# A change to a kernel

A Trainium2 kernel in Tile for eight cores. Each change is traced through the code before it is run; then its result is given, and at the end why.

## The inputs

From the reference program:

~~~python
kernel_name = 'mk_cond_resid_d2_seqx_r4_114e7a'
~~~

The reference program's inputs, by name, type and shape, before any split over the cores:

~~~text
x: bfloat16 [2, 1024, 256]
cond_1024: bfloat16 [2, 256]
mask_Bx1x1xS_ff0: bfloat16 [2, 1, 1, 1024]
L0_cond_Wx: bfloat16 [256, 1024]
L0_cond_Wh: bfloat16 [256, 1024]
L0_cond_b: bfloat16 [1024]
L1_cond_c_attn_w: bfloat16 [256, 768]
L1_cond_c_attn_b: bfloat16 [768]
L1_cond_c_proj_w: bfloat16 [256, 256]
L1_cond_c_proj_b: bfloat16 [256]
L1_cond_uk_w: bfloat16 [256, 256]
L1_cond_uk_b: bfloat16 [256]
L1_cond_uv_w: bfloat16 [256, 256]
L1_cond_uv_b: bfloat16 [256]
~~~

## The kernel

This version passes the check below. Lines that stand in the diff are not repeated here, as marked.

~~~python
from concourse import mybir, bass
from concourse.masks import make_identity
F32 = mybir.dt.float32
BF16 = mybir.dt.bfloat16
ACT = mybir.ActivationFunctionType
ALU = mybir.AluOpType
AX = mybir.AxisListType
L = 8
W = 18
NS = 128 // L
NJ = NS + 1
# ... lines 12 to 17 stand in the diff
    return {}
def kernel(tc, ins, outs):
    nc = tc.nc
    out = outs[0]
    pid = nc.partition_id()
    with tc.sbuf_pool(name="const", bufs=1) as const, tc.sbuf_pool(name="work", bufs=3) as work, tc.psum_pool(name="mi", bufs=2) as mi:
        x = ins["x"]
        xown = const.tile([128, 2, 256], BF16, name="xown")
        xpre = const.tile([PRE, 2, 256], BF16, name="xpre")
        wx = const.tile([128, 2, 1024], BF16, name="wx")
        wh = const.tile([128, 2, 1024], BF16, name="wh")
        rows8 = const.tile([8, 128], BF16, name="rows8")
        cond = const.tile([2, 256], BF16, name="cond")
# ... lines 31 to 44 stand in the diff
        make_identity(nc, ident[:])
        tab = const.tile([128, 2, 8], F32, name="tab")
        nc.vector.memset(tab[:, 0], 1e30)
        nc.vector.memset(tab[:, 1], 0.0)
        nc.vector.memset(tab[:, 0, 0:1], -100.0)
        nc.vector.memset(tab[:, 1, 0:1], 1.0)
        sel = const.tile([128, 2], F32, name="sel")
        nc.vector.tensor_copy(sel[:], tab[:, :, bass.ds(pid, 1)].rearrange("p a o -> p (a o)"))
        xT = const.tile([128, 2, 2, WIN], BF16, name="xT")
        condT = const.tile([128, 2, 2], BF16, name="condT")
        cond2T = const.tile([128, 2, 2], BF16, name="cond2T")
        bias = const.tile([128, 4, 2], F32, name="bias")
        xp = const.tile([128, 8, 2, WIN], BF16, name="xp")
        with tc.psum_pool(name="tp", bufs=1) as tp, tc.psum_pool(name="xps", bufs=4) as xps:
            wm = mi.tile([128, 512], F32, name="wm", tag="mi")
            for _ in range(4):
                nc.tensor.matmul(wm[:], lhsT=ones[:, 0:128], rhs=ones[:], start=True, stop=True)
            for k in range(2):
                p1 = tp.tile([128, 2, WIN], BF16, name=f"p1{k}")
                for b in range(2):
                    nc.tensor.transpose(p1[:, b, :PRE], xpre[:, b, k * 128:(k + 1) * 128], ident[:PRE, :PRE])
                for b in range(2):
                    nc.tensor.transpose(p1[:, b, PRE:], xown[:, b, k * 128:(k + 1) * 128], ident[:])
                if k == 0:
                    nc.vector.tensor_copy(xT[:, k], p1[:])
                else:
                    nc.scalar.copy(xT[:, k], p1[:])
            p2 = mi.tile([128, 8], BF16, name="p2", tag="mi")
            nc.tensor.transpose(p2[:], rows8[:], ident[:8, :8])
            for q in range(4):
                c = GCOL[q] // 128
                nc.vector.tensor_scalar(bias[:, q], p2[:, c:c + 2], GSC[q], None, op0=ALU.mult)
            for q in range(4):
                for hh in range(2):
                    pz = xps.tile([128, 2 * WIN], F32, name="pz")
                    c = GCOL[q] + hh * 128
                    for k in range(2):
                        nc.tensor.matmul(pz[:], lhsT=wx[:, k, c:c + 128], rhs=xT[:, k].rearrange("p b w -> p (b w)"), start=(k == 0), stop=(k == 1))
                    dst = xp[:, q * 2 + hh].rearrange("p b w -> p (b w)")
                    if hh == 0:
                        nc.vector.tensor_scalar(dst, pz[:], GSC[q], bias[:, q, hh:hh + 1], op0=ALU.mult, op1=ALU.add)
                    else:
                        nc.scalar.activation(dst, pz[:], ACT.Identity, scale=GSC[q], bias=bias[:, q, hh:hh + 1])
                if q == 1:
                    nc.vector.tensor_scalar(xp[:, 2:4, :, 0:PRE], xp[:, 2:4, :, 0:PRE], sel[:, 0:1], None, op0=ALU.min)
            nc.vector.tensor_scalar(xp[:, 4:8, :, 0:PRE], xp[:, 4:8, :, 0:PRE], sel[:, 0:1], None, op0=ALU.min)
            p4 = mi.tile([128, 2, 2], BF16, name="p4", tag="mi")
            for k in range(2):
                nc.tensor.transpose(p4[:, k], cond[:, k * 128:(k + 1) * 128], ident[:2, :2])
            nc.vector.tensor_scalar(cond2T[:], p4[:], 2.0, None, op0=ALU.mult)
# ... lines 95 to 142 stand in the diff
                            nc.vector.scalar_tensor_tensor(gn[:, 0], g[:, 3], 1.0, g[:, 1], op0=ALU.add, op1=ALU.mult)
                        else:
                            uv = work.tile([128, 2, 2 * NJ], F32, name=f"uv{b}")
# ... lines 146 to 176 stand in the diff
            nc.gpsimd.memset(caprow[:], 1e30)
            nc.gpsimd.memset(caprow[:, :, 16:17], 0.0)
            bv = const.tile([1, 2, 32], BF16, name="bv")
            nc.sync.dma_start(out=bv[:, 0], in_=ab[bass.ds(pid * 32 + 512, 32)].rearrange("(o f) -> o f", o=1))
            nc.sync.dma_start(out=bv[:, 1], in_=ins["L1_cond_uv_b"][bass.ds(pid * 32, 32)].rearrange("(o f) -> o f", o=1))
            ukb = const.tile([1, 32], BF16, name="ukb")
            nc.sync.dma_start(out=ukb[:], in_=ins["L1_cond_uk_b"][bass.ds(pid * 32, 32)].rearrange("(o f) -> o f", o=1))
            ukrow = const.tile([1, 2, 2, 32], BF16, name="ukrow")
            nc.gpsimd.memset(ukrow[:], 0.0)
            nc.gpsimd.memset(ukrow[:, :, :, 16:17], 4.0)
            for b in range(2):
                nc.gpsimd.tensor_copy(ukrow[:, b, :, 0:16], ukb[:].rearrange("o (h d) -> o h d", h=2))
            ukv = const.tile([32, 2, 256], BF16, name="ukv")
            nc.sync.dma_start(out=ukv[:, 0], in_=ins["L1_cond_uk_w"][bass.ds(pid * 32, 32), :])
            nc.sync.dma_start(out=ukv[:, 1], in_=ins["L1_cond_uv_w"][bass.ds(pid * 32, 32), :])
            mrow = const.tile([1, 2, 1024], BF16, name="mrow")
            nc.sync.dma_start(out=mrow[:], in_=ins["mask_Bx1x1xS_ff0"][:, 0, 0, :].rearrange("(o b) s -> o b s", o=1))
            wp = const.tile([128, 2, 256], BF16, name="wp")
            for h in range(2):
# ... lines 196 to 215 stand in the diff
                nc.gpsimd.memset(hmask[32 * pp:32 * pp + 32, pp:pp + 1], 0.25)
            hm32 = const.tile([32, 2], F32, name="hm32")
            nc.gpsimd.memset(hm32[:], -0.25)
            nc.gpsimd.affine_select(hm32[:, 0:1], hm32[:, 0:1], pattern=[[0, 1]], compare_op=ALU.is_ge, fill=0.0, base=15, channel_multiplier=-1)
            nc.gpsimd.affine_select(hm32[:, 1:2], hm32[:, 1:2], pattern=[[0, 1]], compare_op=ALU.is_ge, fill=0.0, base=-16, channel_multiplier=1)
            Qm = [const.tile([128, 512], BF16, name=f"Qm{hf}") for hf in range(2)]
            Kz = [[const.tile([128, 512], BF16, name=f"Kz{hf}{g}") for g in range(4)] for hf in range(2)]
            for hf in range(2):
                for g in range(4):
                    nc.gpsimd.memset(Kz[hf][g][:], 0.0)
            Va = const.tile([128, 2, 8, 2, 17], BF16, name="Va")
            nc.gpsimd.memset(Va[:], 1.0)
            vimg = const.tile([128, 2, 2, 17], F32, name="vimg")
            nc.gpsimd.memset(vimg[:], 1.0)
            kimgc = const.tile([128, 4], BF16, name="kimgc")
            pt = mi.tile([128, 2, 2, 32], BF16, name="pt", tag="mi")
            for i in range(2):
                for k in range(2):
                    nc.tensor.transpose(pt[:, i, k], ukv[:, i, k * 128:(k + 1) * 128], ident[:32, :32])
            ukv_T = const.tile([128, 2, 2, 32], BF16, name="ukvT")
            nc.vector.tensor_copy(ukv_T[:], pt[:])
            ukT, uvT = ukv_T[:, 0], ukv_T[:, 1]
            ukp = const.tile([128, 2, 2, 128], BF16, name="ukp")
            nc.gpsimd.memset(ukp[:], 0.0)
            for b in range(2):
                nc.gpsimd.tensor_copy(ukp[:, :, b, 64 * b:64 * b + 64].rearrange("p k (h e) -> p k h e", h=2)[:, :, :, 0:16], ukT.rearrange("p k (h d) -> p k h d", h=2))
            pk = mi.tile([128, 1], F32, name="pk", tag="mi")
            nc.tensor.matmul(pk[:], lhsT=ukrow[:].rearrange("o b h e -> o (b h e)"), rhs=ones[0:1, 0:1], start=True, stop=True, skip_group_check=True)
            for b in range(2):
                for k in range(2):
                    nc.tensor.matmul(pk[:], lhsT=ukp[:, k, b], rhs=condT[:, k, b:b + 1], start=False, stop=True, skip_group_check=True)
            nc.vector.tensor_scalar(kimgc[:], hmask[:], pk[:, 0:1], None, op0=ALU.mult)
            pv = mi.tile([128, 2, 2, 16], F32, name="pv", tag="mi")
            for b in range(2):
                for k in range(2):
                    nc.tensor.matmul(pv[:, b], lhsT=condT[:, k, b:b + 1].to_broadcast([128, 128]), rhs=uvT[:, k], start=(k == 0 and b == 0), stop=False, skip_group_check=True)
                nc.tensor.matmul(pv[:, b], lhsT=ones[0:1, 0:128], rhs=bv[:, 1], start=False, stop=True, skip_group_check=True)
            nc.vector.tensor_copy(vimg[:, :, :, 0:16], pv[:])
            wqT = const.tile([32, 2, 128], BF16, name="wqT")
            pw = mi.tile([32, 2, 128], BF16, name="pw", tag="mi")
            for k in range(2):
                nc.tensor.transpose(pw[:, k], wraw[:, k, 0], ident[:])
            nc.vector.tensor_copy(wqT[:], pw[:])
            p32 = mi.tile([32, 2], F32, name="p32", tag="mi")
            for k in range(2):
                nc.tensor.matmul(p32[:], lhsT=ukT[:, k], rhs=condT[:, k], start=(k == 0), stop=True, skip_group_check=True)
            nc.tensor.matmul(p32[:], lhsT=ukb[:], rhs=ones[0:1, 0:2], start=False, stop=True, skip_group_check=True)
            Z = const.tile([32, 4, 32], BF16, name="Z")
            nc.gpsimd.memset(Z[:], 0.0)
            for b in range(2):
                nc.vector.tensor_scalar(Z[:, 2 * b:2 * b + 2, 16], hm32[:], p32[:, b:b + 1], None, op0=ALU.mult)
            pzq = mi.tile([128, 2, 4, 32], F32, name="pzq", tag="mi")
# ... lines 268 to 318 stand in the diff
                def scores(n, kt):
                    hf, b = n // 2, n % 2
                    q0, q1 = 4 * hf, 4 * hf + 4
                    lo = max(kt, q0)
                    w = 128 * (q1 - lo)
                    pst = stp.tile([128, 2, 512], F32, name="pst", tag="st")
                    for h in range(2):
# ... lines 326 to 344 stand in the diff
                    nc.vector.tensor_tensor(tot[:], tot0s[n][:], O[:, :, :, 0:17], op=ALU.add)
                    rec = work.tile([128, 4, 2, 1], F32, name="rec")
                    nc.vector.reciprocal(rec[:], tot[:, :, :, 16:17])
# ... lines 348 to 415 stand in the diff
~~~

## The check

Each version is built for the chip and then run in the instruction-level simulator with its race detector on. The run must end, and the outputs must be finite and agree with the reference within bounds. A version can fail by a data race, a semaphore race, a deadlock, NaN or inf, wrong values, a read of memory that it has not written, or a refusal by the build. The simulator fills memory that was never written with NaN and refuses most reads of bytes that still belong to an earlier tile. Tile gives a tile its slot at its first write; tiles of one tag take their slots in the order in which the code first writes them, while other ready work may be reordered; a deadlock over slots is found when the kernel is built. The race detector takes semaphore waits and drains, with what follows from them, as order. Queue order serves between TensorE's matmuls and transposes, except in the row-tile case below; on another engine it does not order a compute instruction's write after an earlier compute instruction's read, whatever the distance. It also counts as data races, when nothing orders them, two engines on one PSUM bank and 32-partition quadrant, reads included; two matmuls from different row tiles of one tiling mode into one bank and quadrant; and two Pool instructions in which different Q7 cores both read or both write the same 16 partitions, the cores being counted from each operand's start partition. A wait on an engine's compute instruction covers its earlier compute instructions. Most reads of SBUF or PSUM bytes last written under another tensor's name are refused, padding included.

## Change 1, to the kernel above

~~~diff
--- before.py
+++ after.py
@@ -12,6 +12,8 @@
 WIN = 128 + L + W
 PRE = L + W
 GCOL = [768, 256, 0, 512]
+ENG = mybir.EngineType
+PIECES = [(0, 6), (6, 8)]
 GSC = [4.0, 2.0, 2.0, 2.0]
 RG = [list(range(8))]
 def input_shard_spec():
@@ -31,14 +33,14 @@
         wxd = ins["L0_cond_Wx"][:, :].rearrange("(k p) (q c) -> p k q c", p=128, q=4)
         wxs = wx[:].rearrange("p k (q c) -> p k q c", q=4)
         nc.sync.dma_start(out=xown[:], in_=x[:, bass.ds(pid * 128, 128), :].rearrange("b t d -> t b d"))
-        nc.scalar.dma_start(out=xpre[:], in_=x[:, bass.ds(((pid + 7) % 8) * 128 + 128 - PRE, PRE), :].rearrange("b t d -> t b d"))
         for k in range(2):
             nc.scalar.dma_start(out=wxs[:, k, 1::2], in_=wxd[:, k, 1::2])
+        nc.sync.dma_start(out=xpre[:], in_=x[:, bass.ds(((pid + 7) % 8) * 128 + 128 - PRE, PRE), :].rearrange("b t d -> t b d"))
+        for k in range(2):
+            nc.scalar.dma_start(out=wxs[:, k, 0::2], in_=wxd[:, k, 0::2])
         nc.sync.dma_start(out=rows8[:], in_=ins["L0_cond_b"][:].rearrange("(q p) -> q p", p=128))
-        for k in range(2):
-            nc.sync.dma_start(out=wxs[:, k, 0::2], in_=wxd[:, k, 0::2])
+        nc.sync.dma_start(out=wh[:], in_=ins["L0_cond_Wh"][:, :].rearrange("(k p) f -> p k f", p=128))
         nc.sync.dma_start(out=cond[:], in_=ins["cond_1024"][:, :])
-        nc.sync.dma_start(out=wh[:], in_=ins["L0_cond_Wh"][:, :].rearrange("(k p) f -> p k f", p=128))
         ones = const.tile([128, 512], BF16, name="ones")
         nc.vector.memset(ones[:], 1.0)
         ident = const.tile([128, 128], BF16, name="ident")
@@ -95,48 +97,41 @@
             nc.vector.tensor_copy(condT[:], p4[:])
             nc.vector.tensor_scalar(wh[:, :, 768:], wh[:, :, 768:], 2.0, None, op0=ALU.mult)
         hb = const.tile([128, 2, 2, WIN + 1], BF16, name="hb")
-        mine = const.tile([128, 2, 2, 128], BF16, name="mine")
-        every = const.tile([128, 8, 2, 2, 128], BF16, name="every")
+        mine = [const.tile([128, 2, 2, hi - lo, NS], BF16, name=f"mine{p}") for p, (lo, hi) in enumerate(PIECES)]
+        every = const.tile([128, 8, 2, 2, L, NS], BF16, name="every")
+        ev = every[:].rearrange("p r k b i j -> p r k b (i j)")
         aTa = [const.tile([128, 8, 128], BF16, name=f"aTa{p}") for p in range(4)]
+        p3 = mi.tile([128, 8, 2], F32, name="p3", tag="mi")
         with tc.collective(replica_groups=RG, shared_outs=[every[:]] + [a[:] for a in aTa], sems=6) as cc:
-            with tc.psum_pool(name="z", bufs=1) as zp:
+            with tc.psum_pool(name="z", bufs=1) as zp, tc.manual_schedule(engines={ENG.PE, ENG.Activation, ENG.DVE}):
                 G = [work.tile([128, 5, 2 * NJ], F32, name=f"G{b}") for b in range(2)]
+                zts = [None, None]
+                def start(s, b):
+                    zts[b] = [zp.tile([128, 4, NJ], F32, name=f"zgf{b}"), zp.tile([128, 2, NJ], F32, name=f"zi{b}"), zp.tile([128, 2, NJ], F32, name=f"zo{b}")]
+                    for t, lo, n in ((0, 0, 4), (1, 4, 2), (2, 6, 2)):
+                        nc.tensor.matmul(zts[b][t][:], lhsT=ident[:], rhs=xp[:, lo:lo + n, b, s:s + L * NS + 1:L], start=True, stop=True, skip_group_check=True)
+                def gate(s, b, q):
+                    zt = zts[b]
+                    z, r = [(zt[0], 0), (zt[0], 2), (zt[1], 0), (zt[2], 0)][q]
+                    for hh in range(2):
+                        c = GCOL[q] + hh * 128
+                        for k in range(2):
+                            nc.tensor.matmul(z[:, r + hh], lhsT=wh[:, k, c:c + 128], rhs=hb[:, k, b, s:s + L * NS + 1:L], start=False, stop=True, skip_group_check=True)
+                for b in range(2):
+                    start(0, b)
                 for s in range(W + L):
-                    if s == 1:
-                        p3 = mi.tile([128, 8, 2], F32, name="p3", tag="mi")
-                        for q in range(4):
-                            for hh in range(2):
-                                c = GCOL[q] + hh * 128
-                                for k in range(2):
-                                    nc.tensor.matmul(p3[:, q * 2 + hh], lhsT=wh[:, k, c:c + 128], rhs=cond2T[:, k], start=(q + hh + k == 0), stop=True, skip_group_check=True)
-                        nc.vector.scalar_tensor_tensor(xp[:, :, :, PRE], p3[:], sel[:, 1:2], xp[:, :, :, PRE], op0=ALU.mult, op1=ALU.add)
-                    zts = []
-                    for b in range(2):
-                        zt = [zp.tile([128, 4, NJ], F32, name=f"zgf{b}"), zp.tile([128, 2, NJ], F32, name=f"zi{b}"), zp.tile([128, 2, NJ], F32, name=f"zo{b}")]
-                        zts.append(zt)
-                        for t, lo, n in ((0, 0, 4), (1, 4, 2), (2, 6, 2)):
-                            nc.tensor.matmul(zt[t][:], lhsT=ident[:], rhs=xp[:, lo:lo + n, b, s:s + L * NS + 1:L], start=True, stop=True, skip_group_check=True)
-                    def gate(b, q):
-                        zt = zts[b]
-                        zs = [(zt[0], 0), (zt[0], 2), (zt[1], 0), (zt[2], 0)]
-                        for hh in range(2):
-                            c = GCOL[q] + hh * 128
-                            for k in range(2):
-                                nc.tensor.matmul(zs[q][0][:, zs[q][1] + hh], lhsT=wh[:, k, c:c + 128], rhs=hb[:, k, b, s:s + L * NS + 1:L],
-                                                 start=False, stop=True, skip_group_check=True)
                     if s > 0:
                         for b in range(2):
                             for q in range(3):
-                                gate(b, q)
+                                gate(s, b, q)
                         for b in range(2):
-                            gate(b, 3)
+                            gate(s, b, 3)
                     keep = s in (W - 1, W + L - 1)
-                    gns = []
+                    gns, ths = [], []
                     for b in range(2):
-                        zt = zts[b]
                         g = G[b]
-                        nc.scalar.activation(g[:, 1:3], zt[0][:].rearrange("p (q h) j -> p q (h j)", q=2), ACT.Tanh, scale=0.25)
-                        nc.scalar.activation(g[:, 3], zt[1][:].rearrange("p h j -> p (h j)"), ACT.Tanh, scale=0.25)
+                        nc.scalar.activation(g[:, 1:3], zts[b][0][:].rearrange("p (q h) j -> p q (h j)", q=2), ACT.Tanh, scale=0.25)
+                        nc.scalar.activation(g[:, 3], zts[b][1][:].rearrange("p h j -> p (h j)"), ACT.Tanh, scale=0.25)
                         gn = work.tile([128, 5, 2 * NJ], F32, name=f"Gs{b}" if keep else f"G{b}", bufs=2 if keep else 3)
                         gns.append(gn)
                         if s == 0:
@@ -146,31 +141,43 @@
                             nc.vector.scalar_tensor_tensor(uv[:], g[:, 2:4], 1.0, g[:, 0:2], op0=ALU.add, op1=ALU.mult)
                             nc.vector.scalar_tensor_tensor(gn[:, 0], uv[:, 0], 0.5, uv[:, 1], op0=ALU.mult, op1=ALU.add)
                     for b in range(2):
-                        zt = zts[b]
-                        g = G[b]
-                        nc.scalar.activation(g[:, 4], zt[2][:].rearrange("p h j -> p (h j)"), ACT.Tanh, scale=0.25)
+                        nc.scalar.activation(G[b][:, 4], zts[b][2][:].rearrange("p h j -> p (h j)"), ACT.Tanh, scale=0.25)
+                    for b in range(2):
                         th = work.tile([128, 2, NJ], F32, name=f"th{b}")
                         nc.scalar.activation(th[:].rearrange("p h j -> p (h j)"), gns[b][:, 0], ACT.Tanh, scale=0.5)
-                        nc.vector.scalar_tensor_tensor(hb[:, :, b, s + 1:s + 2 + L * NS:L], g[:, 4].rearrange("p (h j) -> p h j", h=2), 1.0, th[:], op0=ALU.add, op1=ALU.mult)
+                        nc.vector.scalar_tensor_tensor(hb[:, :, b, s + 1:s + 2 + L * NS:L], G[b][:, 4].rearrange("p (h j) -> p h j", h=2), 1.0, th[:], op0=ALU.add, op1=ALU.mult)
                         G[b] = gns[b]
+                    if s == 0:
+                        for q in range(4):
+                            for hh in range(2):
+                                c = GCOL[q] + hh * 128
+                                for k in range(2):
+                                    nc.tensor.matmul(p3[:, q * 2 + hh], lhsT=wh[:, k, c:c + 128], rhs=cond2T[:, k], start=(q + hh + k == 0), stop=True, skip_group_check=True)
+                        nc.vector.scalar_tensor_tensor(xp[:, :, :, PRE], p3[:], sel[:, 1:2], xp[:, :, :, PRE], op0=ALU.mult, op1=ALU.add)
+                    if s + 1 < W + L:
+                        for b in range(2):
+                            start(s + 1, b)
                     if s >= W:
                         i = s - W
+                        p = [n for n, (lo, hi) in enumerate(PIECES) if lo <= i < hi][0]
+                        lo, hi = PIECES[p]
                         for b in range(2):
-                            nc.vector.scalar_tensor_tensor(mine[:, :, b, i::L], hb[:, :, b, PRE + 1 + i::L], 0.5, xT[:, :, b, PRE + i::L], op0=ALU.mult, op1=ALU.add)
-                inc = cc.remote_dma_broadcast_einops(every[:].rearrange("p r k b t -> p r (k b t)"), mine[:].rearrange("p k b t -> p (k b t)"), remote_sem=cc.sems[0], repeat="R p f -> S p R f")
-                cc.wait_inc(cc.sems[0], inc, acquire=[every[:]])
+                            nc.vector.scalar_tensor_tensor(mine[p][:, :, b, i - lo], hb[:, :, b, PRE + 1 + i::L], 0.5, xT[:, :, b, PRE + i::L], op0=ALU.mult, op1=ALU.add)
+                        if i == hi - 1:
+                            inc = cc.remote_dma_broadcast_einops(every[:, :, :, :, lo:hi].rearrange("p r k b i j -> p r (k b) (i j)"), mine[p][:].rearrange("p k b i j -> p (k b) (i j)"),
+                                                                 remote_sem=cc.sems[p], repeat="R p f i -> S p R f i")
+                            cc.wait_inc(cc.sems[p], inc, acquire=[every[:, :, :, :, lo:hi]])
             aw = ins["L1_cond_c_attn_w"][:, :].rearrange("(k p) (i c) -> p k i c", p=128, i=3)
             ab = ins["L1_cond_c_attn_b"][:]
             wraw = const.tile([128, 2, 3, 32], BF16, name="wraw")
             for k in range(2):
                 nc.sync.dma_start(out=wraw[:, k], in_=aw[:, k, :, bass.ds(pid * 32, 32)])
-            qkrow = const.tile([1, 2, 2, 2, 32], BF16, name="qkrow")
+            qkrow = const.tile([1, 2, 2, 32], BF16, name="qkrow")
             nc.gpsimd.memset(qkrow[:], 0.0)
-            nc.gpsimd.memset(qkrow[:, 0, :, :, 17:18], 4.0)
-            nc.gpsimd.memset(qkrow[:, 1, :, :, 16:17], 4.0)
+            nc.gpsimd.memset(qkrow[:, 0, :, 17:18], 4.0)
+            nc.gpsimd.memset(qkrow[:, 1, :, 16:17], 4.0)
             for i in range(2):
-                for b in range(2):
-                    nc.sync.dma_start(out=qkrow[:, i, b, :, 0:16], in_=ab[bass.ds(pid * 32 + 256 * i, 32)].rearrange("(o h d) -> o h d", o=1, h=2))
+                nc.sync.dma_start(out=qkrow[:, i, :, 0:16], in_=ab[bass.ds(pid * 32 + 256 * i, 32)].rearrange("(o h d) -> o h d", o=1, h=2))
             bqc = const.tile([32, 1], BF16, name="bqc")
             nc.sync.dma_start(out=bqc[:], in_=ab[bass.ds(pid * 32, 32)].rearrange("(p o) -> p o", o=1))
             caprow = const.tile([1, 4, 32], BF16, name="caprow")
@@ -196,20 +203,23 @@
                 nc.sync.dma_start(out=wp[:, h], in_=ins["L1_cond_c_proj_w"][:, :].rearrange("(r h d) f -> h r d f", h=2, d=16)[h])
             bp = const.tile([1, 256], BF16, name="bp")
             nc.sync.dma_start(out=bp[:], in_=ins["L1_cond_c_proj_b"][:].rearrange("(o f) -> o f", o=1))
-            wq = const.tile([128, 2, 2, 128], BF16, name="wq")
-            wk = const.tile([128, 2, 2, 128], BF16, name="wk")
-            nc.gpsimd.memset(wq[:], 0.0)
-            nc.gpsimd.memset(wk[:], 0.0)
-            for b in range(2):
-                for t, i in ((wk, 1), (wq, 0)):
-                    nc.gpsimd.tensor_copy(t[:, :, b, 64 * b:64 * b + 64].rearrange("p k (h e) -> p k h e", h=2)[:, :, :, 0:16], wraw[:, :, i].rearrange("p k (h d) -> p k h d", h=2))
-            cm = const.tile([128, 128], BF16, name="cm")
-            nc.gpsimd.memset(cm[:], 0.0)
-            nc.gpsimd.affine_select(cm[:], cm[:], pattern=[[1, 128]], compare_op=ALU.is_ge, fill=-30000.0, base=0, channel_multiplier=-1)
-            hot = const.tile([1, 2, 4, 32], BF16, name="hot")
+            wqk = const.tile([128, 2, 2, 128], BF16, name="wqk")
+            nc.gpsimd.memset(wqk[:], 0.0)
+            for b in range(2):
+                for i in range(2):
+                    nc.gpsimd.tensor_copy(wqk[:, :, b, 64 * i:64 * i + 64].rearrange("p k (h e) -> p k h e", h=2)[:, :, :, 0:16], wraw[:, :, i].rearrange("p k (h d) -> p k h d", h=2))
+            tok = const.tile([128, 2, 128], BF16, name="tok")
+            nc.gpsimd.iota(tok[:, 0], pattern=[[1, 8], [8, 16]], base=0, channel_multiplier=0, allow_small_or_imprecise_dtypes=True)
+            nc.gpsimd.iota(tok[:, 1], pattern=[[1, 128]], base=0, channel_multiplier=0, allow_small_or_imprecise_dtypes=True)
+            ptk = mi.tile([128, 128], BF16, name="ptk", tag="mi")
+            nc.tensor.transpose(ptk[:], tok[:, 0], ident[:])
+            tokp = const.tile([128, 1], F32, name="tokp")
+            nc.vector.tensor_copy(tokp[:], ptk[:, 0:1])
+            cm = const.tile([128, 2, 128], BF16, name="cm")
+            nc.vector.tensor_scalar(cm[:], tok[:], tokp[:, 0:1], -30000.0, op0=ALU.is_lt, op1=ALU.mult)
+            hot = const.tile([1, 4, 32], BF16, name="hot")
             nc.gpsimd.memset(hot[:], 0.0)
-            for b in range(2):
-                nc.gpsimd.memset(hot[:, b, 2 * b:2 * b + 2, 17:18], 1.0)
+            nc.gpsimd.memset(hot[:, 2:4, 17:18], 1.0)
             hmask = const.tile([128, 4], F32, name="hmask")
             nc.gpsimd.memset(hmask[:], 0.0)
             for pp in range(4):
@@ -268,51 +278,61 @@
             for k in range(2):
                 nc.tensor.matmul(pzq[:, k], lhsT=wqT[:, k], rhs=Z[:], start=(k == 0), stop=True, skip_group_check=True)
             for b in range(2):
-                nc.vector.tensor_copy(wq[:, :, b, 64 * b:64 * b + 64].rearrange("p k (h e) -> p k h e", h=2)[:, :, :, 16], pzq[:, :, 2 * b:2 * b + 2, 16])
+                nc.vector.tensor_copy(wqk[:, :, b, 0:64].rearrange("p k (h e) -> p k h e", h=2)[:, :, :, 16], pzq[:, :, 2 * b:2 * b + 2, 16])
             pb = mi.tile([128, 4], F32, name="pb", tag="mi")
-            nc.tensor.matmul(pb[:, 0:1], lhsT=qkrow[:, 0].rearrange("o b h e -> o (b h e)"), rhs=ones[0:1, 0:1], start=True, stop=True, skip_group_check=True)
-            nc.tensor.matmul(pb[:, 0:1], lhsT=Z[:].rearrange("p g e -> p (g e)"), rhs=bqc[:], start=False, stop=True, skip_group_check=True)
-            nc.tensor.matmul(pb[:, 1:2], lhsT=qkrow[:, 1].rearrange("o b h e -> o (b h e)"), rhs=ones[0:1, 0:1], start=False, stop=True, skip_group_check=True)
+            nc.tensor.matmul(pb[:, 0:2], lhsT=qkrow[:].rearrange("o i h e -> o (i h e)"), rhs=ones[0:1, 0:2], start=True, stop=True, skip_group_check=True)
             nc.tensor.matmul(pb[:, 2:3], lhsT=caprow[:].rearrange("o g e -> o (g e)"), rhs=ones[0:1, 0:1], start=False, stop=True, skip_group_check=True)
+            for b in range(2):
+                nc.tensor.matmul(pb[0:64, b:b + 1], lhsT=Z[:, 2 * b:2 * b + 2].rearrange("p g e -> p (g e)"), rhs=bqc[:], start=False, stop=True, skip_group_check=True)
             qkb = const.tile([128, 3], F32, name="qkb")
             nc.vector.tensor_copy(qkb[:], pb[:, 0:3])
-            nc.vector.tensor_scalar(qkb[:, 1:2], qkb[:, 1:2], 0.25, None, op0=ALU.mult)
+            nc.vector.tensor_scalar(qkb[64:128, 0:2], qkb[64:128, 0:2], 0.25, None, op0=ALU.mult)
+            bpf = const.tile([128, 256], F32, name="bpf")
+            pbp = mi.tile([128, 256], F32, name="pbp", tag="mi")
+            nc.tensor.matmul(pbp[:], lhsT=ones[0:1, 0:128], rhs=bp[:], start=True, stop=True)
+            nc.vector.tensor_copy(bpf[:], pbp[:])
+            xnat = const.tile([128, 4, 2, 128], BF16, name="xnat")
             pimg = const.tile([128, 4, 4, 2], F32, name="pimg")
             with tc.psum_pool(name="st", bufs=2, reuse_waits="tile") as stp, tc.psum_pool(name="op", bufs=2, reuse_waits="tile") as op:
-                def keys(hf):
-                    pK = mi.tile([128, 4, 128], F32, name="pK", tag="mi")
-                    for b in range(2):
-                        nc.tensor.matmul(pK[:].rearrange("p r t -> p (r t)"), lhsT=hot[:, b].rearrange("o g e -> o (g e)"), rhs=mrow[:, b, 512 * hf:512 * hf + 512], start=(b == 0), stop=True, skip_group_check=True)
-                    for b in range(2):
+                pqk = {}
+                def qk(hf, b):
+                    t = pqk[hf, b] = mi.tile([128, 4, 128], F32, name="pqk", tag="mi")
+                    nc.tensor.matmul(t[:].rearrange("p r t -> p (r t)"), lhsT=hot[:].rearrange("o g e -> o (g e)"),
+                                     rhs=mrow[:, b, 512 * hf:512 * hf + 512].rearrange("o (r j i) -> o r i j", r=4, i=L), start=True, stop=True, skip_group_check=True)
+                    for k in range(2):
+                        nc.tensor.matmul(t[:], lhsT=wqk[:, k, b], rhs=ev[:, 4 * hf:4 * hf + 4, k, b], start=False, stop=True, skip_group_check=True)
+                def key_rows(hf, b, h, eng, lo=0, hi=512):
+                    g = 2 * b + h
+                    dst, src, bb = Kz[hf][g][32 * g:32 * g + 32, lo:hi], pqk[hf, b][64 + 32 * h:96 + 32 * h].rearrange("p r t -> p (r t)")[:, lo:hi], qkb[64 + 32 * h:96 + 32 * h, b:b + 1]
+                    if eng is nc.scalar:
+                        nc.scalar.activation(dst, src, ACT.Identity, scale=0.25, bias=bb)
+                    else:
+                        nc.vector.tensor_scalar(dst, src, 0.25, bb, op0=ALU.mult, op1=ALU.add)
+                def query_rows(hf, b):
+                    dst, src = Qm[hf][64 * b:64 * b + 64, :], pqk[hf, b][0:64].rearrange("p r t -> p (r t)")
+                    if (hf, b) == (1, 1):
+                        dst = dst.rearrange("p (r j i) -> p r j i", r=4, i=L)
+                        src = src.rearrange("p (r i j) -> p r j i", r=4, i=L)
+                    nc.vector.tensor_scalar(dst, src, qkb[0:64, b:b + 1], qkb[0:64, 2:3], op0=ALU.add, op1=ALU.min)
+                pvv = op.tile([128, 2, 8, 2, 16], F32, name="pvv", tag="O")
+                def values(b):
+                    if b == 0:
+                        nc.tensor.matmul(pvv[:].rearrange("p b t h d -> p (b t) (h d)"), lhsT=ones[0:1, 0:128], rhs=bv[:, 0:1].to_broadcast([1, 16, 32]), start=True, stop=True, skip_group_check=True)
+                    for t in range(8):
                         for k in range(2):
-                            nc.tensor.matmul(pK[:], lhsT=wk[:, k, b], rhs=every[:, 4 * hf:4 * hf + 4, k, b], start=False, stop=True, skip_group_check=True)
-                    for g in range(4):
-                        dst, src, bb = Kz[hf][g][32 * g:32 * g + 32], pK[32 * g:32 * g + 32].rearrange("p r t -> p (r t)"), qkb[32 * g:32 * g + 32, 1:2]
-                        if hf == 0 and g < 2:
-                            nc.scalar.activation(dst, src, ACT.Identity, scale=0.25, bias=bb)
-                        else:
-                            nc.vector.tensor_scalar(dst, src, 0.25, bb, op0=ALU.mult, op1=ALU.add)
-                def queries(hf):
-                    pQ = mi.tile([128, 4, 128], F32, name="pQ", tag="mi")
-                    for b in range(2):
-                        for k in range(2):
-                            nc.tensor.matmul(pQ[:], lhsT=wq[:, k, b], rhs=every[:, 4 * hf:4 * hf + 4, k, b], start=(b + k == 0), stop=True, skip_group_check=True)
-                    nc.vector.tensor_scalar(Qm[hf][:], pQ[:].rearrange("p r t -> p (r t)"), qkb[:, 0:1], qkb[:, 2:3], op0=ALU.add, op1=ALU.min)
-                def values():
-                    pvv = op.tile([128, 2, 8, 2, 16], F32, name="pvv", tag="O")
-                    nc.tensor.matmul(pvv[:].rearrange("p b t h d -> p (b t) (h d)"), lhsT=ones[0:1, 0:128], rhs=bv[:, 0:1].to_broadcast([1, 16, 32]), start=True, stop=True, skip_group_check=True)
-                    for b in range(2):
-                        for t in range(8):
-                            for k in range(2):
-                                nc.tensor.matmul(pvv[:, b, t].rearrange("p h d -> p (h d)"), lhsT=every[:, t, k, b], rhs=wraw[:, k, 2], start=False, stop=True, skip_group_check=True)
-                        nc.vector.tensor_copy(Va[:, b, :, :, 0:16], pvv[:, b])
-                Ot, tot0s, obs = {}, {}, {}
+                            nc.tensor.matmul(pvv[:, b, t].rearrange("p h d -> p (h d)"), lhsT=ev[:, t, k, b], rhs=wraw[:, k, 2], start=False, stop=True, skip_group_check=True)
+                def value_rows(b):
+                    nc.vector.tensor_copy(Va[:, b, :, :, 0:16], pvv[:, b])
+                Ot, tot0s, obs, PTs, atts = {}, {}, {}, {}, {}
                 def begin(n):
                     hf, b = n // 2, n % 2
                     O = Ot[n] = op.tile([128, 512], F32, name="O")
                     psi = O[:, 256:264].rearrange("p (r h) -> p r h", h=2)
                     for r in range(4):
                         nc.tensor.matmul(psi[:, r], lhsT=Qm[hf][:, 128 * r:128 * r + 128], rhs=kimgc[:, 2 * b:2 * b + 2], start=(r == 0), stop=True, skip_group_check=True)
+                def image(n):
+                    b = n % 2
+                    psi = Ot[n][:, 256:264].rearrange("p (r h) -> p r h", h=2)
                     nc.scalar.activation(pimg[:, n], psi, ACT.Exp)
                     tot0 = tot0s[n] = work.tile([128, 4, 2, 17], F32, name="tot0")
                     nc.gpsimd.tensor_tensor(tot0[:], pimg[:, n].unsqueeze(3).to_broadcast([128, 4, 2, 17]), vimg[:, b].unsqueeze(1).to_broadcast([128, 4, 2, 17]), op=ALU.mult)
@@ -326,19 +346,17 @@
                         kz = Kz[kt // 4][2 * b + h][:, 128 * (kt % 4):128 * (kt % 4) + 128]
                         nc.tensor.matmul(pst[:, h, 0:w], lhsT=kz, rhs=Qm[hf][:, 128 * (lo - q0):512], start=True, stop=kt < q0, skip_group_check=True)
                         if kt >= q0:
-                            nc.tensor.matmul(pst[:, h, 0:128], lhsT=ident[:], rhs=cm[:], start=False, stop=True, skip_group_check=True)
-                    PT = work.tile([128, 2, 512], BF16, name="PT", bufs=4)
+                            nc.tensor.matmul(pst[:, h, 0:128], lhsT=ident[:], rhs=cm[:, 1 if n == 3 else 0], start=False, stop=True, skip_group_check=True)
+                    PT = PTs[n, kt] = work.tile([128, 2, 512], BF16, name="PT", bufs=4)
                     nc.scalar.activation(PT[:, :, 0:w], pst[:, :, 0:w], ACT.Exp)
-                    return PT
-                def pv_mm(n, kt, PT):
+                def weigh(n, kt):
                     hf, b = n // 2, n % 2
                     q0, q1 = 4 * hf, 4 * hf + 4
                     lo = max(kt, q0)
                     O = Ot[n][:, 0:256].rearrange("p (r h e) -> p r h e", r=4, h=2)
                     for h in range(2):
                         for qt in range(lo, q1):
-                            nc.tensor.matmul(O[:, qt - q0, h, 0:17], lhsT=PT[:, h, 128 * (qt - lo):128 * (qt - lo) + 128], rhs=Va[:, b, kt, h], start=(kt + h == 0 and qt == lo), stop=True, skip_group_check=True)
-                atts = {}
+                            nc.tensor.matmul(O[:, qt - q0, h, 0:17], lhsT=PTs[n, kt][:, h, 128 * (qt - lo):128 * (qt - lo) + 128], rhs=Va[:, b, kt, h], start=False, stop=True, skip_group_check=True)
                 def normalise(n):
                     O = Ot[n][:, 0:256].rearrange("p (r h e) -> p r h e", r=4, h=2)
                     tot = work.tile([128, 4, 2, 17], F32, name="tot")
@@ -348,68 +366,82 @@
                     att = atts[n] = work.tile([128, 4, 2, 16], BF16, name="att")
                     nc.vector.tensor_tensor(att[:], tot[:, :, :, 0:16], rec[:].to_broadcast([128, 4, 2, 16]), op=ALU.mult)
                 def send(n):
-                    pa = mi.tile([128, 128], BF16, name="pa", tag="mi")
-                    nc.tensor.transpose(pa[:], atts[n][:].rearrange("p a h d -> p (a h d)"), ident[:])
+                    pa = Ot[n][:, 272:400]
+                    nc.tensor.matmul(pa, lhsT=atts[n][:].rearrange("p a h d -> p (a h d)"), rhs=ident[:], start=False, stop=True, skip_group_check=True)
                     aT = work.tile([128, 128], BF16, name="aT")
-                    nc.vector.tensor_copy(aT[:], pa[:])
+                    nc.vector.tensor_copy(aT[:], pa)
                     inc = cc.remote_dma_broadcast_einops(aTa[n][:], aT[:], remote_sem=cc.sems[2 + n], repeat="R (x d) t -> S (R d) x t", sizes={"x": 8})
                     cc.wait_inc(cc.sems[2 + n], inc, acquire=[aTa[n][:]])
-                def residual(n, i, po):
+                def residual(n, i, po, start):
                     hf, b = n // 2, n % 2
                     for k in range(2):
-                        nc.tensor.matmul(po[:, 128 * k:128 * k + 128], lhsT=every[:, 4 * hf + i, k, b], rhs=ident[:], start=False, stop=True, skip_group_check=True)
+                        lhsT = xnat[:, i, k] if n == 3 else ev[:, 4 * hf + i, k, b]
+                        nc.tensor.matmul(po[:, 128 * k:128 * k + 128], lhsT=lhsT, rhs=ident[:], start=start and k == 0, stop=True, skip_group_check=True)
                 def proj(n, i, po):
                     for k in range(2):
                         nc.tensor.matmul(po, lhsT=aTa[n][:, 2 * i + k], rhs=wp[:, k], start=False, stop=True, skip_group_check=True)
-                def store(n, ob, lo, hi, eng):
+                def chunk(n, c):
                     hf, b = n // 2, n % 2
-                    eng.dma_start(out=out[b, 512 * hf + 128 * lo:512 * hf + 128 * hi, :].rearrange("(a t) f -> t a f", t=128), in_=ob)
-                def chunk(n, c):
                     po = mi.tile([128, 2, 256], F32, name="po", tag="mi")
-                    nc.tensor.matmul(po[:], lhsT=ones[0:1, 0:128], rhs=bp[:].unsqueeze(1).to_broadcast([1, 2, 256]), start=True, stop=True, skip_group_check=True)
                     for i in range(2):
-                        residual(n, 2 * c + i, po[:, i])
+                        residual(n, 2 * c + i, po[:, i], i == 0)
+                    for i in range(2):
                         proj(n, 2 * c + i, po[:, i])
-                    if c == 0:
-                        obs[n] = work.tile([128, 4, 256], BF16, name="ob")
-                    nc.vector.tensor_copy(obs[n][:, 2 * c:2 * c + 2], po[:])
-                    if c == 1:
-                        store(n, obs[n][:], 0, 4, nc.sync)
-                keys(0)
-                queries(0)
-                values()
+                    ob = work.tile([128, 2, 256], BF16, name="ob")
+                    nc.vector.tensor_tensor(ob[:], po[:], bpf[:].unsqueeze(1).to_broadcast([128, 2, 256]), op=ALU.add)
+                    for i in range(2):
+                        t0 = 512 * hf + 256 * c + 128 * i
+                        nc.sync.dma_start(out=out[b, t0:t0 + 128, :].rearrange("(j i) f -> i j f", i=L), in_=ob[:, i])
+                for r in range(4):
+                    nc.gpsimd.tensor_copy(xnat[:, r].rearrange("p k (j i) -> p k j i", i=L), every[:, 4 + r, :, 1].rearrange("p k i j -> p k j i"))
                 units = [(n, kt) for n in range(4) for kt in range(4 + 4 * (n // 2))]
-                extra = {2: [lambda: keys(1)], 4: [lambda: queries(1)], 11: [lambda: chunk(0, 0)], 12: [lambda: chunk(0, 1)], 14: [lambda: chunk(1, 0)], 15: [lambda: chunk(1, 1)],
-                         20: [lambda: chunk(2, 0)], 22: [lambda: chunk(2, 1)]}
-                prev = None
-                late = None
-                for u, (n, kt) in enumerate(units):
-                    if kt == 0:
-                        begin(n)
-                    PT = scores(n, kt)
-                    if prev:
-                        pv_mm(*prev)
-                        if late is not None:
-                            send(late)
-                            late = None
-                        if prev[0] != n:
-                            normalise(prev[0])
-                            late = prev[0]
-                    for f in extra.get(u, []):
-                        f()
-                    prev = (n, kt, PT)
-                pv_mm(*prev)
-                normalise(3)
-                send(3)
-                po = stp.tile([128, 4, 256], F32, name="po3", tag="st")
-                for c in range(2):
-                    nc.tensor.matmul(po[:, 2 * c:2 * c + 2], lhsT=ones[0:1, 0:128], rhs=bp[:].unsqueeze(1).to_broadcast([1, 2, 256]), start=True, stop=True, skip_group_check=True)
-                for i in range(4):
-                    residual(3, i, po[:, i])
-                for i in range(4):
-                    proj(3, i, po[:, i])
-                obl = [work.tile([128, 2, 256], BF16, name=f"obl{c}") for c in range(2)]
-                nc.vector.tensor_copy(obl[0][:], po[:, 0:2])
-                nc.scalar.copy(obl[1][:], po[:, 2:4])
-                store(3, obl[0][:], 0, 2, nc.sync)
-                store(3, obl[1][:], 2, 4, nc.scalar)
+                V, S = nc.vector, nc.scalar
+                extra = {
+                    0: [lambda: key_rows(0, 0, 0, S, 128, 512), lambda: key_rows(0, 0, 1, S, 128, 512), lambda: value_rows(0), lambda: values(1), lambda: query_rows(0, 1), lambda: key_rows(0, 1, 0, V), lambda: key_rows(0, 1, 1, V)],
+                    1: [lambda: value_rows(1), lambda: qk(1, 0)],
+                    2: [lambda: query_rows(1, 0), lambda: key_rows(1, 0, 0, V)],
+                    3: [lambda: qk(1, 1)],
+                    4: [lambda: key_rows(1, 0, 1, V)],
+                    5: [lambda: query_rows(1, 1), lambda: key_rows(1, 1, 0, V), lambda: key_rows(1, 1, 1, V)],
+                    9: [lambda: chunk(0, 0)], 10: [lambda: chunk(0, 1)], 12: [lambda: chunk(1, 0)], 13: [lambda: chunk(1, 1)],
+                    18: [lambda: chunk(2, 0)], 19: [lambda: chunk(2, 1)],
+                }
+                with tc.manual_schedule(engines={ENG.PE, ENG.Activation, ENG.DVE}):
+                    qk(0, 0)
+                    query_rows(0, 0)
+                    key_rows(0, 0, 0, S, 0, 128)
+                    key_rows(0, 0, 1, S, 0, 128)
+                    qk(0, 1)
+                    values(0)
+                    late = None
+                    for u, (n, kt) in enumerate(units):
+                        if kt == 0:
+                            begin(n)
+                        scores(n, kt)
+                        if kt == 0:
+                            image(n)
+                        if u:
+                            pn, pk = units[u - 1]
+                            weigh(pn, pk)
+                            if late is not None:
+                                send(late)
+                                late = None
+                            if pn != n:
+                                normalise(pn)
+                                late = pn
+                        for f in extra.get(u, []):
+                            f()
+                    weigh(*units[-1])
+                    normalise(3)
+                    po = stp.tile([128, 4, 256], F32, name="po3", tag="st")
+                    for c in range(2):
+                        nc.tensor.matmul(po[:, 2 * c:2 * c + 2], lhsT=ones[0:1, 0:128], rhs=bp[:].unsqueeze(1).to_broadcast([1, 2, 256]), start=True, stop=True, skip_group_check=True)
+                    send(3)
+                    for i in range(4):
+                        residual(3, i, po[:, i], False)
+                    for i in range(4):
+                        proj(3, i, po[:, i])
+                    for c, (eng, copy) in enumerate(((nc.sync, nc.vector.tensor_copy), (nc.scalar, nc.scalar.copy))):
+                        ob = work.tile([128, 2, 256], BF16, name=f"obl{c}")
+                        copy(ob[:], po[:, 2 * c:2 * c + 2])
+                        eng.dma_start(out=out[1, 512 + 256 * c:768 + 256 * c, :].rearrange("(a t) f -> t a f", t=128), in_=ob[:])
~~~

### Trace

1. The hunks, in order.
 - Constants: adds `ENG` and `PIECES = [(0, 6), (6, 8)]`.
 - Loads: reorders `xpre`, `wxs`, `wh` and `cond` over the SP and ACT queues.
 - Recurrence: `mine` becomes two tiles, `every` becomes `[128, 8, 2, 2, L, NS]`, `p3` moves to `s == 0`, `start(s + 1, b)` is issued a step early, and `sems[0]` and `sems[1]` each carry one piece. PE, ACT and DVE get `manual_schedule`.
 - Weights: `wq` and `wk` merge into `wqk`. `qkrow` and `hot` shrink. `tok`, `ptk`, `tokp` and a two-plane `cm` are new.
 - Biases: `pb` and `qkb` are regrouped. `bpf`, `pbp` and `xnat` are new.
 - Attention helpers: `keys`/`queries`/`values` become `qk`, `key_rows`, `query_rows`, `values` and `value_rows`, all per batch, and `image` is split from `begin`.
 - Tail: `send` uses columns 272:400 of the `O` bank. `chunk` stores per 128 rows. The driver loop gets a new `extra` table and a manual schedule.

2. Recurrence. Does the moved `p3` update still precede every read of column PRE = 26? `start(s, b)` reads columns s, s+8, ..., s+128. For s = 0 these are 0, 8, 16, 24, 32, without 26. For s = 2 they are 2, 10, 18, 26. The update at the end of s = 0 is written before `start(1, b)`, so each later reader sees it. `p3` reads `cond2T` and the scaled `wh`, both written earlier.

3. Are the early `start` matmuls a hazard on `zp`? Names `zgf`, `zi` and `zo` for b = 0, 1 make six one-bank tiles, plus two `mi` banks: eight. The tiles for s+1 are first written after the three tanh reads of step s in program order, so the slot release precedes them without a cycle.

4. Broadcast pieces. For s = 18..23, i = 0..5 go to `mine[0]` and i = 5 sends `lo:hi = 0:6` on `sems[0]`. For s = 24, 25, i = 6, 7 go to `mine[1]`, sent as 6:8 on `sems[1]`. `send(n)` uses `sems[2 + n]`, 2 to 5, so all six are distinct. Together the pieces cover all eight values of i, and each acquire names its own slice.

5. Token order. `every` now holds column (i, j) for token 8j+i. `tok[:, 0]` has pattern `[[1, 8], [8, 16]]`, giving i + 8j; its transpose puts the key's token on each partition, copied to `tokp`. `cm` is -30000 where query token < key token, which is the causal mask. For n = 3 the queries are put in natural order, `cm[:, 1]` matches, and `xnat` supplies the residual in natural order. `mrow` is permuted to `r i j`. These agree.

6. Slots of tag `mi`. `pqk[0,0]` and `pqk[0,1]` fill both. `qk(1, 0)` at u = 1 needs the first free; its last readers, `key_rows(0, 0, h, S, 128, 512)`, stand in u = 0. `qk(1, 1)` at u = 3 needs the second, whose readers also stand in u = 0. `chunk(0, 0)` at u = 9 follows the reads of u = 2 and 4, and `chunk(0, 1)` at u = 10 those of u = 5. No cycle shows.

7. Slots of tag `O`. First writes run pvv, O0, O1 at u = 4, O2 at u = 8, O3 at u = 16. pvv's last read is `value_rows(1)` at u = 1. `send(0)` is at u = 5 and `send(1)` at u = 9, ahead of O2 and O3. In `O`, `begin` clears the bank's bits with `start=(r == 0)`. The later `start=False` writes then overwrite first, as the Trainium skill's PSUM page states for clear bits, `pa` included.

8. Who writes `Qm[0]` before it is read? The old `queries(0)` wrote all 128 partitions with `nc.vector.tensor_scalar(Qm[hf][:], ...)`. That removed block ran before the unit loop. The new writer is `dst, src = Qm[hf][64 * b:64 * b + 64, :], ...`: b = 0 writes partitions 0 to 63, b = 1 writes 64 to 127.

9. The prologue is `qk(0, 0)`, `query_rows(0, 0)`, two `key_rows`, `qk(0, 1)`, `values(0)`. Only partitions 0 to 63 of `Qm[0]` have been written. At u = 0, n = 0, kt = 0, `begin(0)` issues `lhsT=Qm[hf][:, 128 * r:128 * r + 128]`, which reads all 128 partitions. Then `scores(0, 0)` issues `rhs=Qm[hf][:, 128 * (lo - q0):512]`, again 128 partitions, columns 0 to 511. `query_rows(0, 1)` stands in `extra[0]`, and `for f in extra.get(u, [])` runs after both.

10. Is there an earlier fill of `Qm`? The printed lines give `Qm = [const.tile(...)]`, and the memset loop after it names only `Kz[hf][g][:]`. The hunks contain no other write to `Qm`. The printed lines between the hunk ending at `for pp in range(4):` and `pzq` number 52, exactly lines 216 to 267, so nothing is left out there.

11. Could the zeros in the other operand make the read harmless? `Kz[0][0]` is zero in partitions 64 to 127, and `kimgc` has zeros from `hmask`, but both matmuls still contract over 128 partitions. The bytes are unwritten, filled with NaN by the simulator, and NaN times zero is NaN. A dependency cannot help either, because the write follows the read in program order and so is made to wait for it.

12. Other halves. `Qm[1]` is filled at u = 2 (b = 0) and u = 5 (b = 1), before `begin(2)` at u = 8. `Kz[0]` columns 128:512 are filled at u = 0 before kt = 1, and `Va` for b = 0 before `weigh(0, 0)` at u = 1. Only `Qm[0]` partitions 64 to 127 are early.

13. Remaining check: the chunk store pairs an `i j f` view of [8, 16, 256] with `ob[:, i]` of [128, 256]. Element counts agree, 32768 each; whether the builder accepts the differing ranks is not shown.

14. Weighing. The unwritten half of `Qm[0]` is read on every schedule, first by `begin(0)`. The store shape is only an uncertainty. The forecast is a read of memory never written, with NaN as its consequence in the scores if the run is let past it.

Verdict before the run: it reads memory that it has not written, or goes out of bounds (chance of passing: 5 in 100).

### Result

The version read memory that it had not written, or went out of bounds.

~~~text
concourse.bass_interp.WorkerFailure: Worker process crashed during simulation: 1 (exit code 1), 2 (exit code 1), 3 (exit code 1), 4 (exit code 1), 5 (exit code 1), 6 (exit code 1), 7 (exit code 1), 8 (exit code 1)
Worker 1 raised RuntimeError: Attempt to read data for sbuf tensor Qm0_1963 (id: 203) accessed memory that's partially uninitialized
(The other workers' errors are in this exception's `raised`, and on stderr.)
~~~

## Trying a fix

Steps 8 to 11 found this fault. The message's `Qm0_1963` is `Qm[0]`, "partially uninitialized" because only partitions 0 to 63 are written when `begin(0)` reads all 128. A zero fill keeps the staged `query_rows(0, 1)`; the matching `kimgc` and `Kz` rows are zero.

~~~diff
--- before.py
+++ after.py
@@ -230,4 +230,5 @@
             nc.gpsimd.affine_select(hm32[:, 1:2], hm32[:, 1:2], pattern=[[0, 1]], compare_op=ALU.is_ge, fill=0.0, base=-16, channel_multiplier=1)
             Qm = [const.tile([128, 512], BF16, name=f"Qm{hf}") for hf in range(2)]
+            nc.gpsimd.memset(Qm[0][:], 0.0)
             Kz = [[const.tile([128, 512], BF16, name=f"Kz{hf}{g}") for g in range(4)] for hf in range(2)]
             for hf in range(2):
~~~

The fill defines both halves before `query_rows(0, 0)`, and zeros times the zero rows of `kimgc` and `Kz[0][0]`, `Kz[0][1]` add nothing. The memset starts at partition 0, and Tile orders the later Vector writes after it and after the early matmul reads. No space or slot is added. `Qm[1]` is complete before `begin(2)`. The remaining risk is a second fault that the early stop hid, such as wrong token order in the stores or a race in the two broadcasts. Chance of passing: 84 in 100.

The patched version passed the check.

The run confirms that the zero fill removes the refused read and that the outputs agree with the reference; the patched version was not run on a chip. The patch cures the fault and gives up no part of the change: `query_rows(0, 1)` stays in `extra[0]`. It adds one Pool memset, which `query_rows(0, 0)` must follow. Issuing `query_rows(0, 1)` before `begin(0)` would also define the bytes, but would lose the staging.

## Why change 1 failed

The deciding rule is the check's: bytes never written may as a rule not be read by a matmul. Before the change, `queries(0)` protected these lines, since it wrote all of `Qm[0]` before the unit loop.

On a chip, not run: leftover finite bytes times those zeros add nothing, while leftover NaN or inf patterns would spoil the scores, so harm is unclear.

The trace in hindsight. The forecast before the run of change 1 was right, and steps 8 to 11 decided it. Recounted: lines 216 to 267 are 52, s = 18 to 25 gives i = 0 to 7, and n = 1, 2, 3 begin at u = 4, 8, 16.

Step 13 left open whether the builder takes the chunk store with differing ranks. The failing version reached simulation, and the patched version leaves that store untouched and passes, so the doubt is settled. The same pass supports the slot findings of steps 3, 6 and 7.

To carry over. When a full-tile write is split into partition halves issued at different times, check that every read of the tile issued in between covers only bytes already written. A matmul reads all the partitions of its operand slice, and zeros in the other operand do not replace the missing write.
